# A change to a kernel

A Trainium2 kernel in raw Bass. Each change is traced through the code before it is run; then its result is given, and at the end why.

## The inputs

From the reference program:

~~~python
kernel_name = 'mk_seq_postln_d2_jaxref_r8_fd3b53'
~~~

The reference program's inputs, by name, type and shape:

~~~text
L0_attn_x: float32 [16, 512, 128]
L0_attn_W: float32 [128, 384]
L0_ffn_gate_w: float32 [32, 128]
L0_ffn_w_gate_up: float32 [32, 128, 128]
L0_ffn_w_down: float32 [32, 64, 128]
L0_ffn_shared_w_gate_up: float32 [128, 128]
L0_ffn_shared_w_down: float32 [64, 128]
L1_attn_in_proj_w: float32 [512, 128]
L1_attn_conv_w: float32 [256, 1, 4]
L1_attn_conv_b: float32 [256]
L1_attn_x_proj_w: float32 [33, 256]
L1_attn_dt_proj_w: float32 [256, 1]
L1_attn_dt_proj_b: float32 [256]
L1_attn_A_log: float32 [256, 16]
L1_attn_D: float32 [256]
L1_attn_out_proj_w: float32 [128, 256]
L1_ffn_gate_w: float32 [8, 128]
L1_ffn_gate_b: float32 [8]
L1_ffn_w1: float32 [8, 128, 176]
L1_ffn_b1: float32 [8, 176]
L1_ffn_w3: float32 [8, 128, 176]
L1_ffn_b3: float32 [8, 176]
L1_ffn_w2: float32 [8, 176, 128]
L1_ffn_b2: float32 [8, 128]
L1_ffn_sw1: float32 [128, 176]
L1_ffn_sb1: float32 [176]
L1_ffn_sw3: float32 [128, 176]
L1_ffn_sb3: float32 [176]
L1_ffn_sw2: float32 [176, 128]
L1_ffn_sb2: float32 [128]
~~~

## The kernel

This version passes the check below. Parts that the changes do not touch are left out, as marked.

~~~python
from contextlib import ExitStack
import concourse.bass as bass
from concourse import mybir
F32 = mybir.dt.float32
BF16 = mybir.dt.bfloat16
U32 = mybir.dt.uint32
ALU = mybir.AluOpType
ACT = mybir.ActivationFunctionType
AX = mybir.AxisListType
P = 128
NB, SEQ, D = 16, 512, 128
TOK = NB * SEQ
TT = SEQ // P
# ... lines 14 to 20 stand in the diff
SH_CH = 2
RT_CH = E1 * H1 // P
NCH = SH_CH + RT_CH
# ... lines 24 to 29 stand in the diff
    def at(self, per, k=0):
        return self.j * (2 * per) + (self.off * per + k)
    def half(self, per, k=0):
        return self.j * per + (self.off // 2 * per + k)
def need(eng, sem, value):
    if isinstance(value, int) and value <= 0:
        return
    eng.wait_ge(sem, value)
# ... lines 38 to 46 left out
def build(nc, t, out):
    ctx = ExitStack()
    with ctx:
        def sb(name, shape, dt=F32):
            return ctx.enter_context(nc.sbuf_tensor(name, shape, dt))
        def sem(name):
            return ctx.enter_context(nc.semaphore(name))
        xg_d = nc.dram_tensor("xg_rows", (TOK + P, XGW), F32).ap()
        r_d = nc.dram_tensor("resid_rows", (TOK + P, D), F32).ap()
        mask_d = nc.dram_tensor("mask_by_expert", (E0, TOK), F32).ap()
        cand_d = nc.dram_tensor("candidates", (NSEG, E0, P), F32).ap()
        bank01 = ctx.enter_context(nc.psum_tensor("bank01", [P, 2, 512], F32))
# ... lines 59 to 65 stand in the diff
        wt = {n: sb("w_" + n, list(t[n].shape)) for n in (
            "Wq", "Wkv", "gw0", "sgu", "sd", "inp", "convw", "convb", "xpw", "dtrow", "dtw", "dtb",
            "alog", "dskip", "outp", "gw1", "gb1", "w1", "w3", "b1", "b3", "w2", "b2x")}
        aneg = sb("aneg", [P, NH, NS])
# ... lines 70 to 127 left out
        x2 = [sb(f"x2_{p}", [P, TT, D]) for p in range(2)]
        x2T = sb("x2T", [P, SEQ])
# ... lines 130 to 132 left out
        xc = [sb(f"xc{p}", [P, NH, SEQ]) for p in range(2)]
        tz = sb("tz", [P, NH, SEQ])
        zc = sb("zc", [P, NH, SEQ])
        zs = [sb(f"zs{p}", [P, NH, SEQ]) for p in range(2)]
# ... lines 137 to 142 left out
        dt_ = [sb(f"dt{p}", [P, NH, SEQ]) for p in range(2)]
# ... lines 144 to 148 left out
        yd = sb("yd", [P, NH, SEQ])
        y2 = sb("y2", [P, NH, SEQ])
        x3p = sb("x3p", [P, TT, D])
# ... lines 152 to 155 left out
        l1s = sb("l1s", [P, TT, E1])
        l1e = sb("l1e", [P, TT, E1])
        l1z = sb("l1z", [P, TT])
        l1r = sb("l1r", [P, TT])
        sc1 = sb("sc1", [P, TT, E1])
        bi1 = sb("bi1", [P, TT, E1])
        tp1 = sb("tp1", [P, TT, 8])
        ti1 = sb("ti1", [P, TT, 8], U32)
# ... lines 164 to 170 stand in the diff
        hs = [sb(f"hs{k}", [P, SEQ]) for k in range(2)]
        hh = [sb(f"hh{k}", [P, SEQ]) for k in range(2)]
        of = sb("of", [P, TT, D])
# ... lines 174 to 176 left out
        ve1 = sb("ve1", [P, TT])
        rs1 = sb("rs1", [P, TT])
        st2 = sb("st2", [P, TT, 6])
        mv2 = sb("mv2", [P, TT, 2])
        ve2 = sb("ve2", [P, TT])
        rs2 = sb("rs2", [P, TT])
        st3 = sb("st3", [P, TT, 6])
        mv3 = sb("mv3", [P, TT, 2])
        ve3 = sb("ve3", [P, TT])
        rs3 = sb("rs3", [P, TT])
# ... lines 187 to 205 left out
        ld_r, f_ve, f_rs = sem("ld_r"), sem("f_ve"), sem("f_rs")
        x2_rdy, x2T_mm, x2T_rdy, xi_mm, xib_rdy = sem("x2_rdy"), sem("x2T_mm"), sem("x2T_rdy"), sem("xi_mm"), sem("xib_rdy")
        cv_rdy = sem("cv_rdy")
        tc_rdy, xc_rdy, z_mm, tz_rdy, zs_rdy = sem("tc_rdy"), sem("xc_rdy"), sem("z_mm"), sem("tz_rdy"), sem("zs_rdy")
        xp_mm, parts1, rest_rdy, parts2, mid_rdy = sem("xp_mm"), sem("parts1"), sem("rest_rdy"), sem("parts2"), sem("mid_rdy")
        parts_rdy = sem("parts_rdy")
        dtr_mm, dtp_rdy, dta_rdy, dte_rdy, dtl_rdy = sem("dtr_mm"), sem("dtp_rdy"), sem("dta_rdy"), sem("dte_rdy"), sem("dtl_rdy")
        dt_rdy, u_rdy = sem("dt_rdy"), sem("u_rdy")
        bb_rdy, cb_rdy, da_rdy, dbx_rdy, scan_rdy = sem("bb_rdy"), sem("cb_rdy"), sem("da_rdy"), sem("dbx_rdy"), sem("scan_rdy")
        prod_rdy, y_mm = sem("prod_rdy"), sem("y_mm")
        yd_rdy, y2_rdy, op_mm, x3p_rdy = sem("yd_rdy"), sem("y2_rdy"), sem("op_mm"), sem("x3p_rdy")
# ... lines 217 to 230 stand in the diff
            eng.sem_inc(settled, 1)
        block = ctx.enter_context(nc.Block())
        kv_ps = bank01[:, :, :].rearrange("p a (b c) -> p (a b) c", b=2)
# ... lines 234 to 237 left out
        bb_ps, cb_ps, h1_ps, h3_ps, fo_ps, px_ps = bank[2], bank[3], bank[4], bank[5], bank[6], bank[7]
        blk4 = lambda a: a[:, :].rearrange("p (t c) -> p t c", t=TT)
        sel_e = lambda c: sel_rw[:, c - SH_CH, :]
# ... lines 241 to 305 left out
        def _(gp):
            made = [0]
            def make(ins):
                made[0] += 1
                ins.then_inc(const_rdy, 1)
                gp.wait_ge(const_rdy, made[0])
            make(gp.memset(ident[:, :], 0.0))
            make(gp.affine_select(out=ident[:, :], in_=ident[:, :], compare_op=ALU.not_equal, fill=1.0, base=0,
                                  pattern=[[-1, P]], channel_multiplier=1))
            make(gp.memset(neghalf[:, :], -0.5))
            make(gp.iota(iota_e[:, :], [[1, E0]], base=0, channel_multiplier=0, allow_small_or_imprecise_dtypes=True))
            make(gp.iota(slot_no[:, :], [[1, P]], base=0, channel_multiplier=0, allow_small_or_imprecise_dtypes=True))
# ... lines 318 to 328 stand in the diff
                                      base=-part * 2 * NS, pattern=[[-1, 2 * NS], [0, P]], channel_multiplier=1))
            def rsqrt(dst, src, s, ready, done):
                gp.wait_ge(ready, s.at(9, 9))
                gp.tensor_tensor(dst[:, :], src[:, :], neghalf[:, :], ALU.pow).then_inc(done, 1)
            rsqrt(rstd, ve, Seq(0, 0), ve_rdy, rstd_rdy)
            with gp.Fori(0, NB // 2 - 1) as j:
                for i in (1, 2):
                    rsqrt(rstd, ve, Seq(j, i), ve_rdy, rstd_rdy)
            rsqrt(rstd, ve, Seq(0, NB - 1), ve_rdy, rstd_rdy)
            gp.wait_ge(idx_rdy, 1)
            for q in (0, 1):
                gp.wait_ge(st_xg[q], NB // 2 * 16)
# ... lines 341 to 351 left out
            def scatter(s):
                gp.wait_ge(ye_rdy, s.at(1, 1))
                for k in range(EG):
                    gp.tensor_copy(ixs[s.par][:, k:k + 1], idx[:, bass.ds(s.at(EG, k), 1)]).then_inc(ixs_rdy, 1)
                gp.wait_ge(ixs_rdy, s.at(EG, EG))
                for k in range(EG):
                    need(gp, added, s.at(EG * 16, k * 16))
                    settle(gp)
                    gp.indirect_dma_start(r_d[:, :], bass.IndirectOffsetOnAxis(ixs[s.par][:, k:k + 1], 0), ye[s.par][:, k, :], None,
                                          compute_op=ALU.add).then_inc(added, 16)
            gather(Seq(0, 0))
            gather(Seq(0, 1))
            with gp.Fori(0, E0 // EG // 2 - 1) as j:
                for i in (0, 1):
                    scatter(Seq(j, i))
# ... lines 367 to 397 stand in the diff
        def _(act):
            act.wait_ge(w_loaded, 16 * (len(wt) + 2))
            act.activation(aneg[:, :, :], wt["alog"][:, :, :], ACT.Exp).then_inc(a_exp, 1)
            def stage1(a, r):
                if a:
# ... lines 403 to 406 left out
                    act.activation(vext[:, :, 0:D], kv_ps[:, :, D:2 * D], ACT.Copy).then_inc(v_rdy, 1)
# ... lines 408 to 438 left out
            def group(s):
                act.wait_ge(xeT_mm, s.at(1, 1))
                need(act, gu_e, s.at(1))
                act.activation(xeT[:, :, :], blk4(bank[2]), ACT.Copy).then_inc(xeT_rdy, 1)
                act.wait_ge(gu_e, s.at(1, 1))
                need(act, se_rdy, s.at(1))
                act.activation(te[:, :, :], blk4(bank[3])[:, :, 0:I0], ACT.Tanh, scale=0.5).then_inc(te_rdy, 1)
                act.wait_ge(aeT_mm, s.at(1, 1))
                need(act, dn_mm, s.at(1))
                act.activation(aeT[:, :, :], blk4(bank[4])[0:I0], ACT.Copy).then_inc(aeT_rdy, 1)
            with act.Fori(0, E0 // EG // 2) as j:
# ... lines 450 to 489 stand in the diff
                    act.activation(dta[:, :, :], dta[:, :, :], ACT.Ln, bias=1.0).then_inc(dtl_rdy, 1)
            def scan_step(s, n):
                if n == 0:
                    act.wait_ge(dt_rdy, s.at(1, 1))
                need(act, scan_rdy, s.at(NS, n - 1))
                for h in range(NH):
                    act.activation(dA[n % 2][:, h, 1:SEQ], dt_[s.par][:, h, 1:SEQ], ACT.Exp, scale=aneg[:, h, n:n + 1]
                                   ).then_inc(da_rdy, 1)
            def chunk_a(s, c):
                act.wait_ge(h1_mm, s.at(NCH, c + 1))
                need(act, hg_rdy, s.at(NCH, c))
                k = rows_of(c)
                act.activation(ha[0:k, :], h1_ps[0:k, :], ACT.Identity, bias=wt["b1"][0:k, c:c + 1]).then_inc(ha_rdy, 1)
            def chunk_t(s, c):
                act.wait_ge(hg_rdy, s.at(NCH, c + 1))
                need(act, hs_rdy, s.at(NCH, c - 1))
# ... lines 506 to 540 stand in the diff
            schedule(act, iteration)
        @block.tensor
        def _(pe):
            mm = pe.matmul
            tile = lambda k: slice(k * P, (k + 1) * P)
            pe.wait_ge(w_loaded, 16 * (len(wt) + 2))
            pe.wait_ge(const_rdy, N_CONST)
            pe.wait_ge(half_rdy, 6)
            pe.wait_ge(dve_init, 2)
            def stage1(a, r):
                if a:
                    pe.wait_ge(ldx[a.par], a.half(32, 32))
                    need(pe, pre_rdy, a.at(TT))
                    for k in range(TT):
                        last = mm(kv_ps[:, k, :], xT[a.par][:, tile(k)], wt["Wkv"][:, :], start=True, stop=True)
# ... lines 556 to 559 left out
                if r:
                    pe.wait_ge(x1_rdy, r.at(TT, TT))
                    need(pe, lg_rdy, r.at(1))
                    for k in range(TT):
                        last = pe.transpose(t_ps[:, tile(k)], xg[r.par][:, k, 0:D], ident[:, :])
                    last.then_inc(t_mm, 1)
                if a:
# ... lines 567 to 569 left out
                    for k in range(TT):
                        last = mm(kva_ps[:, 0:D + 1], kf[:, k, :], vext[:, k, :], start=(k == 0), stop=(k == TT - 1))
# ... lines 572 to 605 left out
            def group(s):
                pe.wait_ge(xe_got[s.par], s.half(16 * EG, 16 * EG))
                need(pe, xeT_rdy, s.at(1))
                for k in range(EG):
                    last = pe.transpose(bank[2][:, tile(k)], xe[s.par][:, k, 0:D], ident[:, :])
# ... lines 611 to 613 left out
                for k in range(EG):
                    last = mm(bank[3][:, tile(k)], xeT[:, k, :], wgu[:, bass.ds(s.at(EG, k), 1), :], start=True, stop=True)
# ... lines 616 to 619 left out
                for k in range(EG):
                    last = pe.transpose(bank[4][0:I0, tile(k)], ae[:, k, :], ident[:, :])
                last.then_inc(aeT_mm, 1)
                pe.wait_ge(aeT_rdy, s.at(1, 1))
                need(pe, ye_rdy, s.at(1))
                for k in range(EG):
                    last = mm(bank[5][:, tile(k)], aeT[:, k, :], wd[:, bass.ds(s.at(EG, k), 1), :], start=True, stop=True)
                last.then_inc(dn_mm, 1)
# ... lines 628 to 630 left out
            held = [None]
            def px_wait(sem_, value):
                if held[0]:
# ... lines 634 to 655 stand in the diff
                    last.then_inc(done, 1)
            def spread_b(s, n):
                if n == 0:
                    pe.wait_ge(parts_rdy, s.at(1, 1))
                need(pe, dbx_rdy, s.at(NS, n))
                mm(bb_ps[:, :], sel_bc[:, n, :], parts[s.par][:, :], start=True, stop=True).then_inc(bb_rdy, 1)
            def spread_c(s, n):
                need(pe, prod_rdy, s.at(NS, n))
                mm(cb_ps[:, :], sel_bc[:, NS + n, :], parts[s.par][:, :], start=True, stop=True).then_inc(cb_rdy, 1)
            def add_state(s, n):
                if n == 0:
                    need(pe, yd_rdy, s.at(NH))
                pe.wait_ge(prod_rdy, s.at(NS, n + 1))
                for h in range(NH):
                    last = mm(y_ps[:, h, :], ident[:, :], prod[n % 2][:, h, :], start=(n == 0), stop=(n == NS - 1),
                              skip_group_check=True)
                last.then_inc(y_mm, 1)
# ... lines 673 to 679 stand in the diff
                pe.wait_ge(hg_rdy, s.at(NCH, c)) if c else None
                mm(h3_ps[0:k, :], wt["w3"][:, c, 0:k], x3T[:, :], start=True, stop=True).then_inc(h3_mm, 1)
# ... lines 682 to 688 stand in the diff
                    need(pe, of_rdy, s.at(1))
                if c < SH_CH:
                    pe.wait_ge(hs_rdy, s.at(NCH, c + 1))
                else:
                    pe.wait_ge(hh_rdy, s.at(RT_CH, c - SH_CH + 1))
                h = (hs if c < SH_CH else hh)[c % 2]
                for q in range(TT):
                    last = mm(fo_ps[:, tile(q)], h[0:k, tile(q)], wt["w2"][0:k, c, :], start=(c == 0 and q == 0),
                              stop=False, skip_group_check=True)
                last.then_inc(dn_done, 1)
            def biases(s):
                for q in range(TT):
                    last = mm(fo_ps[:, tile(q)], rwT[s.par][:, tile(q)], wt["b2x"][:, :], start=False,
                              stop=True, skip_group_check=True)
                last.then_inc(b2_mm, 1)
# ... lines 704 to 772 stand in the diff
        def _(dve):
            tt, ts, stt = dve.tensor_tensor, dve.tensor_scalar, dve.scalar_tensor_tensor
            def spread(a, shape):
# ... lines 776 to 778 left out
            dve.wait_ge(w_loaded, 16 * (len(wt) + 2))
            for w in (wt["sgu"][:, 0:I0], wt["inp"][:, DI:2 * DI], wt["convw"][:, :, :], wt["convb"][:, :],
                      wt["w1"][:, :, :], wt["b1"][:, :]):
                ts(w, w, 0.5, None, ALU.mult).then_inc(half_rdy, 1)
            dve.wait_ge(a_exp, 1)
            ts(aneg[:, :, :], aneg[:, :, :], -1.0, None, ALU.mult).then_inc(a_neg, 1)
# ... lines 785 to 917 left out
            def conv(s, h):
                w, b = wt["convw"], wt["convb"]
                dve.wait_ge(xib_rdy, s.at(NH, h + 1))
                need(dve, xc_rdy, s.at(1))
                ts(cv[:, h, :], xib[:, h, 3:SEQ + 3], w[:, h, 3:4], b[:, h:h + 1], ALU.mult, ALU.add).then_inc(cv_rdy, 1)
                for k in range(3):
                    dve.wait_ge(cv_rdy, s.at(8, 4 * h + k + 1))
# ... lines 925 to 958 stand in the diff
                    stt(dt_[s.par][:, :, :], dtp[:, :, :], 0.0, dta[:, :, :], ALU.max, ALU.add).then_inc(dt_rdy, 1)
            over_h = lambda b: b[:, :].rearrange("p (h t) -> p h t", h=1).to_broadcast([P, NH, SEQ])
            flat = lambda a: a[:, :, :].rearrange("p h t -> p (h t)")
            def spread_u(s, n):
                if n == 0:
                    dve.wait_ge(u_rdy, s.at(1, 1))
                dve.wait_ge(bb_rdy, s.at(NS, n + 1))
                need(dve, scan_rdy, s.at(NS, n - 1))
                tt(dbx[n % 2][:, :, :], u[s.par][:, :, :], over_h(bb_ps), ALU.mult).then_inc(dbx_rdy, 1)
            def gate(s, c):
                k = rows_of(c)
                dve.wait_ge(ha_rdy, s.at(NCH, c + 1))
                dve.wait_ge(h3_mm, s.at(NCH, c + 1))
                stt(hg[c % 2][0:k, :], h3_ps[0:k, :], wt["b3"][0:k, c:c + 1], ha[0:k, :], ALU.add, ALU.mult).then_inc(hg_rdy, 1)
            def silu(s, c):
                k = rows_of(c)
                dve.wait_ge(ht_rdy, s.at(NCH, c + 1))
                if c in (2, 3):
                    dve.wait_ge(dn_done, s.at(NCH, c - 1))
                stt(hs[c % 2][0:k, :], ht[c % 2][0:k, :], 1.0, hg[c % 2][0:k, :], ALU.add, ALU.mult).then_inc(hs_rdy, 1)
            def weigh(s, c):
                dve.wait_ge(hs_rdy, s.at(NCH, c + 1))
                dve.wait_ge(rwb_mm, s.at(RT_CH, c - SH_CH + 1))
                dve.wait_ge(dn_done, s.at(NCH, c - 1))
                tt(hh[c % 2][:, :], hs[c % 2][:, :], px_ps[:, :], ALU.mult).then_inc(hh_rdy, 1)
            def experts(s, n):
                if n == 0:
                    dve.wait_ge(y_mm, s.at(NS, NS))
                    need(dve, y2_rdy, s.at(1))
                    for h in range(NH):
                        stt(yd[:, h, :], xc[s.par][:, h, :], wt["dskip"][:, h:h + 1], y_ps[:, h, :], ALU.mult, ALU.add
# ... lines 990 to 1006 stand in the diff
                    dve.reciprocal(l1r[:, :], l1z[:, :]).then_inc(route1, 1)
                    dve.wait_ge(route1, s.at(16, 4))
                    tt(sc1[:, :, :], l1e[:, :, :], col(l1r, E1), ALU.mult).then_inc(route1, 1)
                    dve.wait_ge(route1, s.at(16, 5))
                    tt(bi1[:, :, :], sc1[:, :, :], wt["gb1"][:, :].rearrange("p (t e) -> p t e", t=1).to_broadcast([P, TT, E1]),
                       ALU.add).then_inc(route1, 1)
                    dve.wait_ge(route1, s.at(16, 6))
                    settle(dve)
                    for k in range(TT):
                        dve.max(tp1[:, k, :], bi1[:, k, :]).then_inc(route1, 1)
                    dve.wait_ge(route1, s.at(16, 10))
                    settle(dve)
                    for k in range(TT):
                        dve.max_index(ti1[:, k, :], tp1[:, k, :], bi1[:, k, :]).then_inc(route1, 1)
                    dve.wait_ge(route1, s.at(16, 14))
                    one_hot(ho1, ti1, 2, E1).then_inc(route1, 1)
# ... lines 1023 to 1045 stand in the diff
                        dve.tensor_tensor_scan(flat(hst[n % 2]), flat(dA[n % 2]), flat(dbx[n % 2]), 0.0, ALU.mult, ALU.add
# ... lines 1047 to 1077 stand in the diff
            dve.wait_ge(dve_init, 4)
            schedule(dve, iteration)
def kernel(**inputs):
    import numpy as np
    import concourse.bacc as bacc
    from concourse.bass_utils import run_bass_kernel_spmd
    g = {k: np.asarray(v) for k, v in inputs.items()}
# ... lines 1085 to 1098 left out
    t = {
# ... lines 1100 to 1102 left out
        "inp": c(g["L1_attn_in_proj_w"].T), "convw": halves(g["L1_attn_conv_w"][:, 0]), "convb": halves(g["L1_attn_conv_b"]),
        "xpw": c(np.concatenate([bc, bc, bc, np.zeros((P, NH, 32), np.float32)], 2)),
        "dtrow": c(np.broadcast_to(halves(xp[0])[:, :, None], (P, NH, P))),
        "dtw": halves(g["L1_attn_dt_proj_w"][:, 0]), "dtb": halves(g["L1_attn_dt_proj_b"]),
        "alog": halves(g["L1_attn_A_log"]), "dskip": halves(g["L1_attn_D"]), "outp": halves(g["L1_attn_out_proj_w"].T),
        "gw1": c(g["L1_ffn_gate_w"].T), "gb1": c(np.broadcast_to(g["L1_ffn_gate_b"], (P, E1))),
# ... lines 1109 to 1115 stand in the diff
    ins = {n: nc.dram_tensor(f"in_{n}", a.shape, F32, kind="ExternalInput").ap() for n, a in t.items()}
    out = nc.dram_tensor("out_dram", (TOK, D), F32, kind="ExternalOutput").ap()
    build(nc, ins, out)
    r = run_bass_kernel_spmd(nc, [arrays], core_ids=[0])
    return r.results[0]["out_dram"].reshape(NB, SEQ, D)
~~~

## The check

Each version is built for the chip and then run in the instruction-level simulator with its race detector on. The run must end, and the outputs must be finite and agree with the reference within bounds. A version can fail by a data race, a semaphore race, a deadlock, NaN or inf, wrong values, a read of memory that it has not written, or a refusal by the build. The simulator fills memory that was never written with NaN and refuses most reads of bytes that still belong to an earlier tile.

## Change 1, to the kernel above

~~~diff
--- before.py
+++ after.py
@@ -14,7 +14,7 @@
 E0, TOPK, CAP, I0 = 32, 4, 128, 64
 XGW = D + E0
 NSEG = 4
-N_CONST = 12 + NSEG
+N_CONST = 18 + NSEG
 SEG = TOK // NSEG
 DI, NH, NS = 256, 2, 16
 E1, H1 = 8, 176
@@ -24,6 +24,8 @@
 LN_EPS = 1e-5
 Z_EPS = 1e-6
 EG = 4
+M0 = 5
+TAIL = NCH - (NS - M0)
 class Seq:
     def __init__(self, j, off):
         self.j, self.off, self.par = j, off, off % 2
@@ -59,7 +61,8 @@
         bank = {n: ctx.enter_context(nc.psum_tensor(f"bank{n}", [P, 512], F32)) for n in range(2, 8)}
         ident = sb("ident", [P, P])
         sel_bc = sb("sel_bc", [96, 2 * NS, P], BF16)
-        sel_rw = sb("sel_rw", [E1 + 1, RT_CH, P])
+        sel_rw = sb("sel_rw", [96, RT_CH, P], BF16)
+        identb = sb("identb", [P, P], BF16)
         iota_e = sb("iota_e", [P, E0])
         neghalf = sb("neghalf", [P, TT])
         slot_no = sb("slot_no", [E0, P])
@@ -164,7 +167,10 @@
         ho1 = sb("ho1", [P, TT, 2, E1])
         hm1 = sb("hm1", [P, TT, E1])
         rw = sb("rw", [P, TT, E1 + 1])
-        rwT = [sb(f"rwT{p}", [E1 + 1, SEQ]) for p in range(2)]
+        rwr = sb("rwr", [P, TT, E1 + 1])
+        rwp = sb("rwp", [P, TT, 96], BF16)
+        rwT = [sb(f"rwT{p}", [96, SEQ]) for p in range(2)]
+        rwTb = [sb(f"rwTb{p}", [96, SEQ], BF16) for p in range(2)]
         ha = sb("ha", [P, SEQ])
         hg = [sb(f"hg{k}", [P, SEQ]) for k in range(2)]
         ht = [sb(f"ht{k}", [P, SEQ]) for k in range(2)]
@@ -217,14 +223,13 @@
         m_ve, m_rs, x3_rdy, x3T_mm = sem("m_ve"), sem("m_rs"), sem("x3_rdy"), sem("x3T_mm")
         x3T_rdy, l1_mm, l1_rdy = sem("x3T_rdy"), sem("l1_mm"), sem("l1_rdy")
         l1e_rdy = sem("l1e_rdy")
-        rw_rdy = sem("rw_rdy")
         rwT_mm, rwT_rdy, h1_mm, h3_mm, ha_rdy = sem("rwT_mm"), sem("rwT_rdy"), sem("h1_mm"), sem("h3_mm"), sem("ha_rdy")
         hg_rdy, ht_rdy, hs_rdy, rwb_mm, hh_rdy = sem("hg_rdy"), sem("ht_rdy"), sem("hs_rdy"), sem("rwb_mm"), sem("hh_rdy")
         dn_done = sem("dn_done")
         of_rdy, o_ve, o_rs = sem("of_rdy"), sem("o_ve"), sem("o_rs")
         ofin_rdy, st_o = sem("ofin_rdy"), sem("st_o")
         zc_rdy, xpf_rdy, ixg_rdy, ixs_rdy = sem("zc_rdy"), sem("xpf_rdy"), sem("ixg_rdy"), sem("ixs_rdy")
-        settled, b2_mm, taken, idxd_rdy, a_neg = sem("settled"), sem("b2_mm"), sem("taken"), sem("idxd_rdy"), sem("a_neg")
+        rwf_rdy, settled, b2_mm, taken, idxd_rdy, a_neg = sem("rwf_rdy"), sem("settled"), sem("b2_mm"), sem("taken"), sem("idxd_rdy"), sem("a_neg")
         route0, route1 = sem("route0"), sem("route1")
         ldx, st_xg, xe_got = [ldx0, ldx1], [st_xg0, st_xg1], [xe_got0, xe_got1]
         def settle(eng):
@@ -318,11 +323,13 @@
             for k in range(NSEG):
                 make(gp.iota(rev[k * E0:(k + 1) * E0, :], [[-1, SEG]], base=TOK - k * SEG, channel_multiplier=0,
                              allow_small_or_imprecise_dtypes=True))
-            make(gp.memset(sel_rw[:, :, :], 1.0))
-            make(gp.affine_select(out=sel_rw[:, :, :], in_=sel_rw[:, :, :], compare_op=ALU.is_ge, fill=0.0, base=0,
-                                  pattern=[[P, RT_CH], [1, P]], channel_multiplier=-H1))
-            make(gp.affine_select(out=sel_rw[:, :, :], in_=sel_rw[:, :, :], compare_op=ALU.is_ge, fill=0.0, base=H1 - 1,
-                                  pattern=[[-P, RT_CH], [-1, P]], channel_multiplier=H1))
+            for part in range(3):
+                rows = sel_rw[32 * part:32 * part + 32, :, :]
+                make(gp.memset(rows, 1.0))
+                make(gp.affine_select(out=rows, in_=rows, compare_op=ALU.is_ge, fill=0.0, base=0,
+                                      pattern=[[P, RT_CH], [1, P]], channel_multiplier=-H1))
+                make(gp.affine_select(out=rows, in_=rows, compare_op=ALU.is_ge, fill=0.0, base=H1 - 1,
+                                      pattern=[[-P, RT_CH], [-1, P]], channel_multiplier=H1))
             make(gp.memset(sel_bc[:, :, :], 0.0))
             for part in range(3):
                 make(gp.affine_select(out=sel_bc[:, :, :], in_=sel_bc[:, :, :], compare_op=ALU.not_equal, fill=1.0,
@@ -367,31 +374,20 @@
                     gather(Seq(j, i + 2))
             scatter(Seq(0, E0 // EG - 2))
             scatter(Seq(0, E0 // EG - 1))
-            def front(s, n):
-                if n == 3:
-                    rsqrt(rs1, ve1, s, f_ve, f_rs)
-                if n == 15:
-                    gp.wait_ge(dt_rdy, s.at(1, 1))
-                    need(gp, dbx_rdy, s.at(NS, -NS))
-                    gp.tensor_tensor(u[s.par][:, :, :], dt_[s.par][:, :, :], xc[s.par][:, :, :], ALU.mult).then_inc(u_rdy, 1)
-            def experts(s, n):
-                if n == 0:
-                    gp.wait_ge(yd_rdy, s.at(NH, NH))
-                    need(gp, op_mm, s.at(1))
-                    gp.tensor_tensor(y2[:, :, :], yd[:, :, :], zs[s.par][:, :, :], ALU.mult).then_inc(y2_rdy, 1)
-                if n == 2:
-                    rsqrt(rs2, ve2, s, m_ve, m_rs)
-            def tail(s, n):
-                if n == 3:
-                    rsqrt(rs3, ve3, s, o_ve, o_rs)
             def iteration(f, s, m, o):
-                for n in range(NS):
-                    if m:
-                        experts(m, n)
-                    if o:
-                        tail(o, n)
-                    if f:
-                        front(f, n)
+                if f:
+                    rsqrt(rs1, ve1, f, f_ve, f_rs)
+                if m:
+                    gp.wait_ge(yd_rdy, m.at(NH, NH))
+                    need(gp, op_mm, m.at(1))
+                    gp.tensor_tensor(y2[:, :, :], yd[:, :, :], zs[m.par][:, :, :], ALU.mult).then_inc(y2_rdy, 1)
+                    rsqrt(rs2, ve2, m, m_ve, m_rs)
+                if o:
+                    rsqrt(rs3, ve3, o, o_ve, o_rs)
+                if f:
+                    gp.wait_ge(dt_rdy, f.at(1, 1))
+                    need(gp, dbx_rdy, f.at(NS, -NS))
+                    gp.tensor_tensor(u[f.par][:, :, :], dt_[f.par][:, :, :], xc[f.par][:, :, :], ALU.mult).then_inc(u_rdy, 1)
             gp.wait_ge(added, E0 * 16)
             schedule(gp, iteration)
         @block.scalar
@@ -450,40 +446,41 @@
                 for i in (0, 1):
                     group(Seq(j, i))
             def front(s, n):
-                if n == 4:
+                if n == 3:
                     act.wait_ge(x2T_mm, s.at(1, 1))
                     act.activation(x2T[:, :], px_ps[:, :], ACT.Copy).then_inc(x2T_rdy, 1)
-                if n in (5, 6):
-                    h = n - 5
+                if n in (4, 5):
+                    h = n - 4
                     act.wait_ge(xi_mm, s.at(NH, h + 1))
                     need(act, cv_rdy, s.at(8, 4 * h - 4))
                     act.activation(xib[:, h, 3:SEQ + 3], px_ps[:, :], ACT.Copy).then_inc(xib_rdy, 1)
-                if n in (7, 8):
-                    h = n - 7
+                if n in (6, 7):
+                    h = n - 6
                     act.wait_ge(z_mm, s.at(NH, h + 1))
                     need(act, zs_rdy, s.at(NH, h + 1 - NH))
                     act.activation(tz[:, h, :], px_ps[:, :], ACT.Tanh).then_inc(tz_rdy, 1)
                     act.activation(zc[:, h, :], px_ps[:, :], ACT.Copy).then_inc(zc_rdy, 1)
-                if n in (8, 9):
-                    h = n - 8
+                if n in (6, 7):
+                    h = n - 6
                     act.wait_ge(cv_rdy, s.at(8, 4 * h + 4))
                     need(act, xc_rdy, s.at(1))
                     act.activation(tc[:, h, :], cv[:, h, :], ACT.Tanh).then_inc(tc_rdy, 1)
-                if n == 11:
+                if n == 9:
                     act.wait_ge(xp_mm, s.at(1, 1))
                     need(act, cb_rdy, s.at(NS, -NS))
                     need(act, parts_rdy, s.at(1))
                     act.activation(parts[s.par][:, :], px_ps[0:96, :], ACT.Copy).then_inc(parts1, 1)
                     act.activation(xpf[:, :], px_ps[0:96, :], ACT.Copy).then_inc(xpf_rdy, 1)
-                if n == 12:
+                if n == 10:
                     act.wait_ge(dtr_mm, s.at(1, 1))
                     need(act, dt_rdy, s.at(1))
                     for h in range(NH):
                         act.activation(dtp[:, h, :], px_ps[:, :], ACT.Identity, bias=wt["dtb"][:, h:h + 1],
                                        scale=wt["dtw"][:, h:h + 1]).then_inc(dtp_rdy, 1)
-                if n == 13:
+                if n == 11:
                     act.wait_ge(dtp_rdy, s.at(NH, NH))
                     act.activation(dta[:, :, :], dtp[:, :, :], ACT.Abs).then_inc(dta_rdy, 1)
+                if n == 12:
                     act.wait_ge(dta_rdy, s.at(1, 1))
                     act.activation(dta[:, :, :], dta[:, :, :], ACT.Exp, scale=-1.0).then_inc(dte_rdy, 1)
                     act.wait_ge(dte_rdy, s.at(1, 1))
@@ -506,35 +503,39 @@
                 k = rows_of(c)
                 act.activation(ht[c % 2][0:k, :], hg[c % 2][0:k, :], ACT.Tanh).then_inc(ht_rdy, 1)
             def experts_a(s, n):
-                if n == 3:
+                if n == M0 - 1:
                     act.wait_ge(x3T_mm, s.at(1, 1))
                     act.activation(x3T[:, :], h3_ps[:, :], ACT.Copy).then_inc(x3T_rdy, 1)
-                if n == 4:
+                if n == M0:
                     act.wait_ge(l1_mm, s.at(1, 1))
                     act.activation(l1[:, :, :], px_ps[:, 0:TT * E1].rearrange("p (t e) -> p t e", t=TT), ACT.Copy
                                    ).then_inc(l1_rdy, 1)
-                if n == 5:
+                if n == M0 + 1:
                     act.wait_ge(route1, s.at(16, 2))
                     act.activation(l1e[:, :, :], l1s[:, :, :], ACT.Exp).then_inc(l1e_rdy, 1)
-                if n == 6:
+                if n == M0 + 2:
                     act.wait_ge(rwT_mm, s.at(1, 1))
-                    act.activation(rwT[s.par][:, :], px_ps[0:E1 + 1, :], ACT.Copy).then_inc(rwT_rdy, 1)
+                    act.activation(rwT[s.par][:, :], px_ps[0:96, :], ACT.Copy)
+                    act.activation(rwTb[s.par][:, :], px_ps[0:96, :], ACT.Copy).then_inc(rwT_rdy, 1)
             def iteration(f, s, m, o):
                 for n in range(NS):
-                    if s:
-                        scan_step(s, n)
-                    if o and n == 0:
-                        chunk_a(o, NCH - 1)
-                    if m and n >= 4:
-                        chunk_a(m, n - 4)
+                    c = n - M0
+                    if m and c >= 1:
+                        chunk_t(m, c - 1)
+                    if o and n <= TAIL:
+                        chunk_t(o, NS - 1 - M0 + n)
+                    if s and n < NS - 1:
+                        scan_step(s, n + 1)
+                    if f and n == NS - 1:
+                        scan_step(f, 0)
+                    if o and n < TAIL:
+                        chunk_a(o, NS - M0 + n)
+                    if m and c >= 0:
+                        chunk_a(m, c)
                     if f:
                         front(f, n)
                     if m:
                         experts_a(m, n)
-                    if o and n == 0:
-                        chunk_t(o, NCH - 1)
-                    if m and n >= 4:
-                        chunk_t(m, n - 4)
             act.wait_ge(added, E0 * 16)
             act.wait_ge(half_rdy, 6)
             act.wait_ge(a_neg, 1)
@@ -634,22 +635,22 @@
                     pe.wait_ge(*held[0])
                 held[0] = (sem_, value)
             def front(s, n):
-                if n == 4:
+                if n == 3:
                     pe.wait_ge(x2_rdy, s.at(TT, TT))
                     px_wait(x2T_rdy, s.at(1, 1))
                     for k in range(TT):
                         last = pe.transpose(px_ps[:, tile(k)], x2[s.par][:, k, :], ident[:, :])
                     last.then_inc(x2T_mm, 1)
-                if n in (5, 6):
+                if n in (4, 5):
                     pe.wait_ge(x2T_rdy, s.at(1, 1))
-                    px_wait(xib_rdy, s.at(NH, n - 4))
-                    mm(px_ps[:, :], wt["inp"][:, tile(n - 5)], x2T[:, :], start=True, stop=True).then_inc(xi_mm, 1)
-                if n in (7, 8):
-                    px_wait(zc_rdy, s.at(NH, n - 6))
-                    mm(px_ps[:, :], wt["inp"][:, tile(n - 5)], x2T[:, :], start=True, stop=True).then_inc(z_mm, 1)
-                if n in (11, 12):
+                    px_wait(xib_rdy, s.at(NH, n - 3))
+                    mm(px_ps[:, :], wt["inp"][:, tile(n - 4)], x2T[:, :], start=True, stop=True).then_inc(xi_mm, 1)
+                if n in (6, 7):
+                    px_wait(zc_rdy, s.at(NH, n - 5))
+                    mm(px_ps[:, :], wt["inp"][:, tile(n - 4)], x2T[:, :], start=True, stop=True).then_inc(z_mm, 1)
+                if n in (9, 10):
                     pe.wait_ge(xc_rdy, s.at(1, 1))
-                    w, done, read, per = (("xpw", xp_mm, xpf_rdy, 1), ("dtrow", dtr_mm, dtp_rdy, NH))[n - 11]
+                    w, done, read, per = (("xpw", xp_mm, xpf_rdy, 1), ("dtrow", dtr_mm, dtp_rdy, NH))[n - 9]
                     px_wait(read, s.at(per, per))
                     for h in range(NH):
                         last = mm(px_ps[:, :], wt[w][:, h, :], xc[s.par][:, h, :], start=(h == 0), stop=(h == NH - 1))
@@ -673,7 +674,6 @@
             def hidden(s, c):
                 if c == 0:
                     pe.wait_ge(x3T_rdy, s.at(1, 1))
-                    pe.wait_ge(x3p_rdy, s.at(1, 1))
                 pe.wait_ge(ha_rdy, s.at(NCH, c)) if c else None
                 k = rows_of(c)
                 mm(h1_ps[0:k, :], wt["w1"][:, c, 0:k], x3T[:, :], start=True, stop=True).then_inc(h1_mm, 1)
@@ -682,7 +682,7 @@
             def spread_w(s, c):
                 pe.wait_ge(rwT_rdy, s.at(1, 1))
                 px_wait(hh_rdy, s.at(RT_CH, c - SH_CH + 1))
-                mm(px_ps[:, :], sel_e(c), rwT[s.par][:, :], start=True, stop=True).then_inc(rwb_mm, 1)
+                mm(px_ps[:, :], sel_e(c), rwTb[s.par][:, :], start=True, stop=True).then_inc(rwb_mm, 1)
             def down(s, c):
                 k = rows_of(c)
                 if c == 0:
@@ -704,69 +704,68 @@
             def experts(s, n):
                 if n == 1:
                     pe.wait_ge(y2_rdy, s.at(1, 1))
-                    need(pe, ha_rdy, s.at(NCH))
+                    px_wait(x3p_rdy, s.at(1, 1))
                     for k in range(TT):
                         for h in range(NH):
-                            last = mm(h1_ps[:, tile(k)], y2[:, h, tile(k)], wt["outp"][:, h, :], start=(h == 0),
+                            last = mm(px_ps[:, tile(k)], y2[:, h, tile(k)], wt["outp"][:, h, :], start=(h == 0),
                                       stop=(h == NH - 1))
                     last.then_inc(op_mm, 1)
-                if n == 3:
+                if n == M0 - 1:
                     pe.wait_ge(x3_rdy, s.at(TT, TT))
                     need(pe, hg_rdy, s.at(NCH))
                     for k in range(TT):
                         last = pe.transpose(h3_ps[:, tile(k)], x3[s.par][:, k, :], ident[:, :])
                     last.then_inc(x3T_mm, 1)
-                if n >= 4:
-                    hidden(s, n - 4)
             def experts_x(s, n):
-                if n == 4:
+                if n == M0:
                     px_wait(l1_rdy, s.at(1, 1))
                     for k in range(TT):
                         last = mm(px_ps[:, k * E1:(k + 1) * E1], x3T[:, tile(k)], wt["gw1"][:, :], start=True, stop=True)
                     last.then_inc(l1_mm, 1)
-                if n == 6:
-                    pe.wait_ge(rw_rdy, s.at(1, 1))
+                if n == M0 + 2:
+                    pe.wait_ge(rwf_rdy, s.at(5, 5))
                     px_wait(rwT_rdy, s.at(1, 1))
                     for k in range(TT):
-                        last = pe.transpose(px_ps[0:E1 + 1, tile(k)], rw[:, k, :], ident[:, :])
+                        last = mm(px_ps[0:96, tile(k)], rwp[:, k, :], identb[:, :], start=True, stop=True)
                     last.then_inc(rwT_mm, 1)
-                if n >= 5 + SH_CH:
-                    spread_w(s, n - 5)
-                if n >= 6:
-                    down(s, n - 6)
-            def tail(s, n):
-                if n == 0:
-                    hidden(s, NCH - 1)
-                    spread_w(s, NCH - 2)
-                    down(s, NCH - 3)
-                if n == 1:
-                    spread_w(s, NCH - 1)
-                    down(s, NCH - 2)
-                if n == 2:
-                    down(s, NCH - 1)
-                    biases(s)
+            def chunks_at(o, m, n):
+                for q, base in ((o, NS), (m, 0)):
+                    if not q:
+                        continue
+                    c = base + n - M0
+                    lo = NS - M0 if base else 0
+                    hi = NCH if base else NS - M0
+                    if lo <= c < hi:
+                        hidden(q, c)
+                    if m is q:
+                        experts_x(q, n)
+                    if max(lo - 1 if base else 0, SH_CH) <= c - 1 < (NCH if base else NS - M0 - 1):
+                        spread_w(q, c - 1)
+                    if (lo - 2 if base else 0) <= c - 2 < (NCH if base else NS - M0 - 2):
+                        down(q, c - 2)
+                    if base and c - 2 == NCH - 1:
+                        biases(q)
             def iteration(f, s, m, o):
                 if o:
-                    held[0] = (hh_rdy, o.at(RT_CH, RT_CH - 2))
+                    held[0] = (hh_rdy, o.at(RT_CH, NS - M0 - 1 - SH_CH))
                 for n in range(NS):
+                    if m and n == 0:
+                        add_state(m, NS - 1)
+                    if s and n < NS - 1:
+                        spread_b(s, n + 1)
                     if s:
-                        if n == 0:
-                            spread_b(s, 0)
-                        if n < NS - 1:
-                            spread_b(s, n + 1)
                         spread_c(s, n)
-                        if n:
-                            add_state(s, n - 1)
-                    if o:
-                        tail(o, n)
-                    if m:
+                    if s and n:
+                        add_state(s, n - 1)
+                    if m and n > 1:
                         experts(m, n)
                     if f:
                         front(f, n)
-                    if m:
-                        experts_x(m, n)
-                if s:
-                    add_state(s, NS - 1)
+                    chunks_at(o, m, n)
+                    if m and n == 1:
+                        experts(m, n)
+                    if f and n == NS - 1:
+                        spread_b(f, 0)
             pe.wait_ge(added, E0 * 16)
             schedule(pe, iteration)
         @block.vector
@@ -925,34 +924,34 @@
                     stt(cv[:, h, :], xib[:, h, k:k + SEQ], w[:, h, k:k + 1], cv[:, h, :], ALU.mult, ALU.add
                         ).then_inc(cv_rdy, 1)
             def front(s, n):
-                if n == 2:
+                if n == 1:
                     dve.wait_ge(ld_r, s.at(16, 16))
                     stats_of(rin, st1, mv1, ve1, s, f_ve)
-                if n == 3:
+                if n == 2:
                     need(dve, x3p_rdy, s.at(1, -1))
                     normalise(x2[s.par], rin, mv1, rs1, s, f_rs, x2_rdy)
-                if n in (6, 7):
-                    conv(s, n - 6)
-                if n in (8, 9):
-                    h = n - 8
+                if n in (5, 6):
+                    conv(s, n - 5)
+                if n in (7, 8):
+                    h = n - 7
                     dve.wait_ge(zc_rdy, s.at(NH, h + 1))
                     need(dve, y2_rdy, s.at(1, -1))
                     stt(zs[s.par][:, h, :], tz[:, h, :], 1.0, zc[:, h, :], ALU.add, ALU.mult).then_inc(zs_rdy, 1)
-                if n == 10:
+                if n == 8:
                     dve.wait_ge(tc_rdy, s.at(NH, NH))
                     need(dve, yd_rdy, s.at(NH, -NH))
                     stt(xc[s.par][:, :, :], tc[:, :, :], 1.0, cv[:, :, :], ALU.add, ALU.mult).then_inc(xc_rdy, 1)
-                if n == 12:
+                if n == 10:
                     dve.wait_ge(xpf_rdy, s.at(1, 1))
                     tt(rest1[:, :], xpf[:, :], parts[s.par][:, :], ALU.subtract).then_inc(rest_rdy, 1)
                     dve.wait_ge(rest_rdy, s.at(1, 1))
                     dve.tensor_copy(parts[s.par][32:64, :], rest1[32:64, :]).then_inc(parts2, 1)
                     dve.tensor_copy(mid[64:96, :], rest1[64:96, :]).then_inc(mid_rdy, 1)
-                if n == 13:
+                if n == 11:
                     dve.wait_ge(mid_rdy, s.at(1, 1))
                     dve.wait_ge(parts2, s.at(1, 1))
                     tt(parts[s.par][64:96, :], rest1[64:96, :], mid[64:96, :], ALU.subtract).then_inc(parts_rdy, 1)
-                if n == 14:
+                if n == 13:
                     dve.wait_ge(dtl_rdy, s.at(1, 1))
                     need(dve, da_rdy, s.at(NS * NH, -NS * NH))
                     need(dve, u_rdy, s.at(1, -1))
@@ -990,17 +989,17 @@
                             ).then_inc(yd_rdy, 1)
                 if n == 2:
                     dve.wait_ge(op_mm, s.at(1, 1))
-                    tt(x3p[:, :, :], blk4(h1_ps), x2[s.par][:, :, :], ALU.add).then_inc(x3p_rdy, 1)
+                    tt(x3p[:, :, :], blk4(px_ps), x2[s.par][:, :, :], ALU.add).then_inc(x3p_rdy, 1)
                     dve.wait_ge(x3p_rdy, s.at(1, 1))
                     stats_of(x3p, st2, mv2, ve2, s, m_ve)
                 if n == 3:
                     normalise(x3[s.par], x3p, mv2, rs2, s, m_rs, x3_rdy)
-                if n == 4:
+                if n == M0:
                     dve.wait_ge(l1_rdy, s.at(1, 1))
                     dve.tensor_reduce(l1m[:, :], l1[:, :, :], AX.X, ALU.max).then_inc(route1, 1)
                     dve.wait_ge(route1, s.at(16, 1))
                     tt(l1s[:, :, :], l1[:, :, :], col(l1m, E1), ALU.subtract).then_inc(route1, 1)
-                if n == 5:
+                if n == M0 + 1:
                     dve.wait_ge(l1e_rdy, s.at(1, 1))
                     dve.tensor_reduce(l1z[:, :], l1e[:, :, :], AX.X, ALU.add).then_inc(route1, 1)
                     dve.wait_ge(route1, s.at(16, 3))
@@ -1023,23 +1022,31 @@
                     dve.wait_ge(route1, s.at(16, 15))
                     tt(hm1[:, :, :], ho1[:, :, 0, :], ho1[:, :, 1, :], ALU.add).then_inc(route1, 1)
                     dve.wait_ge(route1, s.at(16, 16))
+                    tt(rw[:, :, 0:E1], sc1[:, :, :], hm1[:, :, :], ALU.mult).then_inc(rwf_rdy, 1)
+                    dve.wait_ge(rwf_rdy, s.at(5, 1))
                     need(dve, rwT_mm, s.at(1))
-                    tt(rw[:, :, 0:E1], sc1[:, :, :], hm1[:, :, :], ALU.mult).then_inc(rw_rdy, 1)
+                    part = [rwp[:, :, 32 * k:32 * k + E1 + 1] for k in range(3)]
+                    dve.tensor_copy(part[0], rw[:, :, :]).then_inc(rwf_rdy, 1)
+                    dve.wait_ge(rwf_rdy, s.at(5, 2))
+                    tt(rwr[:, :, :], rw[:, :, :], part[0], ALU.subtract).then_inc(rwf_rdy, 1)
+                    dve.wait_ge(rwf_rdy, s.at(5, 3))
+                    dve.tensor_copy(part[1], rwr[:, :, :]).then_inc(rwf_rdy, 1)
+                    dve.wait_ge(rwf_rdy, s.at(5, 4))
+                    tt(part[2], rwr[:, :, :], part[1], ALU.subtract).then_inc(rwf_rdy, 1)
             def tail(s, n):
-                if n == 2:
+                if n == TAIL + 2:
                     dve.wait_ge(b2_mm, s.at(1, 1))
                     tt(of[:, :, :], blk4(fo_ps), x3[s.par][:, :, :], ALU.add).then_inc(of_rdy, 1)
                     dve.wait_ge(of_rdy, s.at(1, 1))
                     stats_of(of, st3, mv3, ve3, s, o_ve)
-                if n == 4:
+                if n == TAIL + 3:
                     need(dve, st_o, s.at(16))
                     normalise(ofin, of, mv3, rs3, s, o_rs, ofin_rdy)
             def iteration(f, s, m, o):
                 for n in range(NS):
-                    c = n - 4
+                    c = n - M0
+                    co = NS + n - M0
                     if s:
-                        if n == 0:
-                            spread_u(s, 0)
                         dve.wait_ge(dbx_rdy, s.at(NS, n + 1))
                         dve.wait_ge(da_rdy, s.at(NS * NH, NH * (n + 1)))
                         need(dve, prod_rdy, s.at(NS, n - 1))
@@ -1047,31 +1054,34 @@
                                                ).then_inc(scan_rdy, 1)
                         if n < NS - 1:
                             spread_u(s, n + 1)
-                    if m and c >= 1:
-                        silu(m, c - 1)
-                    if o and n < 2:
-                        silu(o, NCH - 2 + n)
-                    if s:
                         dve.wait_ge(scan_rdy, s.at(NS, n + 1))
                         dve.wait_ge(cb_rdy, s.at(NS, n + 1))
                         need(dve, y_mm, s.at(NS, n - 1))
                         tt(prod[n % 2][:, :, :], hst[n % 2][:, :, :], over_h(cb_ps), ALU.mult).then_inc(prod_rdy, 1)
-                    if o and n == 0:
-                        gate(o, NCH - 1)
+                    if m and c >= 1:
+                        silu(m, c - 1)
+                    if o and co - 1 < NCH:
+                        silu(o, co - 1)
+                    if o and co < NCH:
+                        gate(o, co)
                     if m and c >= 0:
                         gate(m, c)
                     if m:
                         experts(m, n)
+                    if m and c - 1 >= SH_CH:
+                        weigh(m, c - 1)
+                    if o and co - 1 < NCH:
+                        weigh(o, co - 1)
                     if o:
                         tail(o, n)
                     if f:
                         front(f, n)
-                    if m and c - 1 >= SH_CH:
-                        weigh(m, c - 1)
-                    if o and n < 2:
-                        weigh(o, NCH - 2 + n)
+                    if f and n == NS - 1:
+                        spread_u(f, 0)
             dve.wait_ge(added, E0 * 16)
             dve.memset(rw[:, :, E1:E1 + 1], 1.0)
+            dve.memset(rwp[:, :, :], 0.0)
+            dve.tensor_copy(identb[:, :], ident[:, :])
             dve.memset(xib[:, :, 0:3], 0.0)
             for k in range(2):
                 dve.memset(dA[k][:, :, 0:1], 0.0).then_inc(dve_init, 1)
@@ -1109,7 +1119,7 @@
         "w1": chunks(g["L1_ffn_sw1"], g["L1_ffn_w1"]), "w3": chunks(g["L1_ffn_sw3"], g["L1_ffn_w3"]),
         "b1": bias_chunks(g["L1_ffn_sb1"], g["L1_ffn_b1"]), "b3": bias_chunks(g["L1_ffn_sb3"], g["L1_ffn_b3"]),
         "w2": c(np.moveaxis(w2.reshape(NCH, P, D), 0, 1)),
-        "b2x": c(np.concatenate([g["L1_ffn_b2"], g["L1_ffn_sb2"][None]], 0)),
+        "b2x": c(np.tile(np.concatenate([g["L1_ffn_b2"], g["L1_ffn_sb2"][None], np.zeros((31 - E1, D), np.float32)], 0), (3, 1))),
     }
     nc = bacc.Bacc("TRN2", target_bir_lowering=False, num_devices=1)
     arrays = {f"in_{n}": c(a) for n, a in t.items()}
~~~

### Trace

1. Hunks in order.
 - `N_CONST` goes from 12 to 18, plus NSEG. `M0 = 5`; `TAIL = 13 - 11 = 2`.
 - `sel_rw` becomes [96, 11, 128] BF16; new `identb`, `rwr`, `rwp`, `rwTb`; `rwT` grows to 96 rows; `rw_rdy` gives way to `rwf_rdy`.
 - Pool fills `sel_rw` in three parts; its iteration is one straight list.
 - ACT front slots move one or two earlier, `scan_step` runs one step ahead, chunks start at n=5, and rwT is copied twice.
 - PE: out-projection moves from `h1_ps` to `px_ps`; the `ha_rdy` and `x3p_rdy` waits go; `chunks_at` replaces `tail`; `add_state(m, 15)` crosses iterations.
 - DVE: matching slots, a three-way bf16 split of `rw`, `spread_u(f, 0)` at the end, two extra init writes.
 - Host: `b2x` padded to 32 rows and tiled three times.

2. Constants. Old `sel_rw` used 3 `make` calls and now uses 3·3 = 9, so 6 more; 12+6 = 18 matches. Parts start at partitions 0, 32 and 64. Row r keeps 176r ≤ 128c+p ≤ 176r+175; row 8 starts at 1408, above the largest 1407, so rows 8 to 31 are zero. This counts r from each slice's start; the Trainium skill does not say how affine_select counts a sliced start.

3. New operands. `rwp` is [128,4,96] bf16 and `identb` bf16: both matmul operands are bf16, output `px_ps[0:96]` fp32, 128 columns each, one bank. `sel_e(c)` [96,128] meets `rwTb` [96,512]. `rwT` [96,512] meets `b2x`: 8+1+23 = 32 rows, tiled to 96. The ones column splits as 1, 0, 0, so the shared bias counts once. Each part is a bf16 value, so `rwTb` is exact. Space: −2816+256+144+768+2048 = +400 bytes per partition; the total cannot be formed.

4. Who writes them first? `dve.memset(rwp...)` covers the gaps, before `dve_init` reaches 4, which DVE waits for. `identb` reads `ident` after `wait_ge(added, E0*16)`, which Pool raises after its constants. PE reads `identb` only after `rwf_rdy`, five increments issued after that init wait. Closed.

5. `rwf_rdy` counts: mult 1, copy 2, subtract 3, copy 4, subtract 5; waits at 1, 2, 3, 4 and PE at 5. The mult no longer waits for `rwT_mm`, but PE no longer reads `rw`; `need(dve, rwT_mm, s.at(1))` stands before the first `rwp` write. `rwr` is rewritten only after count 5s+2, which covers the previous fifth operation.

6. The first rwT activation has no increment. Is `rwT` ready when PE sees `rwT_rdy`? The increment is on the next ACT instruction, and the skill's PSUM page gives ScalarE's queue as strict FIFO. The reader `biases` is also much later, after the spread/weigh chain. The other read-release on px is covered by the same increment.

7. Chunk coverage on PE. m: n=5..15 gives hidden 0..10; spread_w satisfies 2 ≤ c−1 < 10, so 2..9; down 0..8. o: n=0,1 hidden 11,12; n=0..2 spread_w 10,11,12; n=0..3 down 9..12, then `biases` at n=3. ACT: chunk_a m 0..10, o 11,12; chunk_t m 0..9, o 10,11,12. DVE: gate 0..10 then 11,12; silu and weigh reach 9 then 10,11,12. Every chunk occurs once.

8. px ownership across the iteration edge. The last user is spread_w(9), releasing at `hh_rdy` 8; the reset uses NS−M0−1−SH_CH = 8. Then n=0 spread_w(10) waits 8; n=1 spread_w(11) waits 9; out-projection waits 10; n=2 spread_w(12) waits `x3p_rdy`; n=3 front transpose waits 11. DVE at n=2 runs x3p before weigh(12), so no cycle. Without o, the python-held value is the earlier front's `dtp_rdy`.

9. Middle trip. n=5: front waits xib 1, logits wait xib 2, which ACT raises at n=5 before its l1 copy. n=6: z waits `l1_rdy`. n=7: rwT matmul waits zc 2 and `rwf_rdy` from DVE n=6. n=8: spread_w(2) waits `rwT_rdy`. n=9: xpw waits hh 1; spread_w(3) waits `xpf_rdy`, for which ACT first needs hidden(4), issued before. n=10: dtrow waits hh 2. No slot waits on a later one.

10. Removed waits. Can hidden(m,0) overwrite `h1_ps` while chunk_a(o,12) reads it? It has no `ha_rdy` wait at c=0. At n=4 PE executes `need(pe, hg_rdy, s.at(NCH))`; gate(o,12) raised that after waiting `ha_rdy` 13. The read is therefore finished. The dropped `x3p_rdy` protected h1, which the projection no longer uses. For `h3_ps`, `x3T_rdy` closes it.

11. Scan shift. n=15: `scan_step(f,0)` needs `dt_rdy` (DVE n=13) and scan count 16f−1, reached at DVE n=14. `spread_b(f,0)` needs `parts_rdy` (n=11) and dbx 16f, reached at n=14. `spread_u(f,0)` needs `u_rdy`; Pool makes it after rs3, whose input comes at DVE n=4. The next n=0 finds dbx 1 and da NH. `add_state(m,15)` at n=0 waits prod 16; DVE's yd waits y_mm 16; PE n=1 `add_state(s,0)` waits that yd. The final m iteration also runs it, so no sum is lost.

12. Pool order. rs1(f) needs DVE n=1 stats, after weigh(o,11), whose spread_w PE issues before the y2-dependent projection. y2 then needs yd from n=0. rs2 needs n=2, rs3 n=4 (`b2_mm` from PE n=3), and ofin waits at n=5. No loop.

13. Reuse by parity. `x2[f.par]` is rewritten at n=2 after x3p(m) in the same slot, with `need(dve, x3p_rdy, s.at(1, -1))`. `zs`, `xc`, `u`, `dt_` and `parts` carry their f−2 waits. `fo_ps` at m n=7 waits `of_rdy`. hh reuse is held by `dn_done`, and so is hs reuse at chunks 2 and 3: silu(2) at n=8 needs down(0), issued at n=7.

14. `schedule` and the sync-queue code are left out; the trace takes successive f, s, m, o as one sequence apart, which the unchanged offsets support.

15. Nothing found fails. The riskiest new access is `h1_ps` at hidden(m,0), closed by `need(pe, hg_rdy, s.at(NCH))`; next is the px hand-over, closed by the count of 8. Remaining doubt is the sliced affine_select and the unseen scheduler. The forecast is a pass.

Verdict before the run: it passes the check (chance of passing: 81 in 100).

### Result

The version passed the check.

## Why change 1 passed

A near version deadlocked:

~~~text
DeadlockException: Deadlock detected!
simulate(): machine quiescent with 9 timeline(s) still parked — deadlock:
  Core 0: DVE waits for an instruction of its own.
  The program has branches, so an instruction said to be still to come may never run.
  Core 0: DVE is stuck at I-5596 (EventSemaphore, just before kernel.py:795): x3p_rdy (Sem204) is 0 and must be >= 1. DVE I-5624 (TensorTensor, kernel.py:990) would add 1, but comes 17 instructions after this wait, on the same engine; 5 more instructions would add to it.
[cut]
~~~

From that version to this one (the hunks that bear on the fault; 7 others are left out):

~~~diff
--- before.py
+++ after.py
@@ -703,5 +703,5 @@
                 last.then_inc(b2_mm, 1)
             def experts(s, n):
-                if n == 2:
+                if n == 1:
                     pe.wait_ge(y2_rdy, s.at(1, 1))
                     px_wait(x3p_rdy, s.at(1, 1))
@@ -758,9 +758,11 @@
                     if s and n:
                         add_state(s, n - 1)
-                    if m:
+                    if m and n > 1:
                         experts(m, n)
                     if f:
                         front(f, n)
                     chunks_at(o, m, n)
+                    if m and n == 1:
+                        experts(m, n)
                     if f and n == NS - 1:
                         spread_b(f, 0)
@@ -923,14 +925,14 @@
                         ).then_inc(cv_rdy, 1)
             def front(s, n):
-                if n == 0:
+                if n == 1:
                     dve.wait_ge(ld_r, s.at(16, 16))
                     stats_of(rin, st1, mv1, ve1, s, f_ve)
-                if n == 1:
+                if n == 2:
                     need(dve, x3p_rdy, s.at(1, -1))
                     normalise(x2[s.par], rin, mv1, rs1, s, f_rs, x2_rdy)
-                if n in (4, 5):
-                    conv(s, n - 4)
-                if n in (6, 7):
-                    h = n - 6
+                if n in (5, 6):
+                    conv(s, n - 5)
+                if n in (7, 8):
+                    h = n - 7
                     dve.wait_ge(zc_rdy, s.at(NH, h + 1))
                     need(dve, y2_rdy, s.at(1, -1))
@@ -986,17 +988,17 @@
                         stt(yd[:, h, :], xc[s.par][:, h, :], wt["dskip"][:, h:h + 1], y_ps[:, h, :], ALU.mult, ALU.add
                             ).then_inc(yd_rdy, 1)
-                if n == 3:
+                if n == 2:
                     dve.wait_ge(op_mm, s.at(1, 1))
                     tt(x3p[:, :, :], blk4(px_ps), x2[s.par][:, :, :], ALU.add).then_inc(x3p_rdy, 1)
                     dve.wait_ge(x3p_rdy, s.at(1, 1))
                     stats_of(x3p, st2, mv2, ve2, s, m_ve)
-                if n == 4:
+                if n == 3:
                     normalise(x3[s.par], x3p, mv2, rs2, s, m_rs, x3_rdy)
-                if n == 6:
+                if n == M0:
                     dve.wait_ge(l1_rdy, s.at(1, 1))
                     dve.tensor_reduce(l1m[:, :], l1[:, :, :], AX.X, ALU.max).then_inc(route1, 1)
                     dve.wait_ge(route1, s.at(16, 1))
                     tt(l1s[:, :, :], l1[:, :, :], col(l1m, E1), ALU.subtract).then_inc(route1, 1)
-                if n == 7:
+                if n == M0 + 1:
                     dve.wait_ge(l1e_rdy, s.at(1, 1))
                     dve.tensor_reduce(l1z[:, :], l1e[:, :, :], AX.X, ALU.add).then_inc(route1, 1)
@@ -1065,10 +1067,10 @@
                     if m and c >= 0:
                         gate(m, c)
+                    if m:
+                        experts(m, n)
                     if m and c - 1 >= SH_CH:
                         weigh(m, c - 1)
                     if o and co - 1 < NCH:
                         weigh(o, co - 1)
-                    if m:
-                        experts(m, n)
                     if o:
                         tail(o, n)
~~~

Front work for sequence f shares an iteration with the expert work of m = f−2. `x2[s.par]` is the same buffer for both, so `need(dve, x3p_rdy, s.at(1, -1))` must see x3p of m before `normalise(x2[s.par], ...)` overwrites it. The producer, `tt(x3p[:, :, :], blk4(px_ps), x2[s.par][:, :, :], ALU.add)`, sits on the same DVE stream, so it has to be issued first. Here both are in slot n == 2, and `experts(m, n)` is called before `front(f, n)`.

The near version waited in `if n == 1` and produced x3p in `if n == 3`. For f = 2 the wait needs 1; the count is 0, and the first instruction that can supply it is x3p of m = 0, later on DVE. The message says this: `x3p_rdy` is 0, must be at least 1, and the adding TensorTensor comes 17 instructions later on the same engine. The rule comes from the code and the message, with the Trainium skill's strict FIFO for VectorE.

The repair also moves the projection to PE n == 1, placed after `chunks_at`. It waits `hh_rdy` for weigh(o,11), which DVE issues at n = 1. spread_w(o,12) then waits `x3p_rdy`, so DVE must issue x3p before weigh(o,12). The new call order does that.

On a chip. No chip run of this version is shown, and a pass in the simulator leaves that open.

The trace in hindsight. The forecast was right. Step 13 decided it: it placed the `x2` rewrite at n=2 after x3p(m) in the same slot, exactly what the near version lacked. Steps 8 and 12 closed the related px hand-over; recounted, the waits are hh 8, 9, 10, then `x3p_rdy`, then 11. Step 15 ranked `h1_ps` as riskiest, while the near fault lay at the step 13 wait. Steps 2 and 14 rested on the sliced `affine_select` and the left-out `schedule`; the pass settles both for the simulator only.

To carry over. When software-pipelined stages are moved between slots of one in-order engine stream, check for every cross-stage wait that its producer on that same engine is issued earlier, counting both the slot number and the call order inside the slot.
